# A change to a kernel

A Trainium2 kernel in Tile. Each change is traced through the code before it is run; then its result is given, and at the end why.

## The inputs

From the reference program:

~~~python
kernel_name = 'mk_xattn_seq_d2_seqx_r4_93c8c7'
~~~

The reference program's inputs, by name, type and shape:

~~~text
x: float32 [4, 512, 320]
ctx_768: float32 [4, 1601, 192]
L0_xattn_n1_g: float32 [320]
L0_xattn_n1_b: float32 [320]
L0_xattn_q1: float32 [320, 320]
L0_xattn_k1: float32 [320, 320]
L0_xattn_v1: float32 [320, 320]
L0_xattn_o1_w: float32 [320, 320]
L0_xattn_o1_b: float32 [320]
L0_xattn_n2_g: float32 [320]
L0_xattn_n2_b: float32 [320]
L0_xattn_q2: float32 [320, 320]
L0_xattn_k2: float32 [192, 320]
L0_xattn_v2: float32 [192, 320]
L0_xattn_o2_w: float32 [320, 320]
L0_xattn_o2_b: float32 [320]
L0_xattn_n3_g: float32 [320]
L0_xattn_n3_b: float32 [320]
L0_xattn_ff_w1: float32 [320, 2560]
L0_xattn_ff_b1: float32 [2560]
L0_xattn_ff_w2: float32 [1280, 320]
L0_xattn_ff_b2: float32 [320]
L1_xattn_n1_g: float32 [320]
L1_xattn_n1_b: float32 [320]
L1_xattn_q1: float32 [320, 320]
L1_xattn_k1: float32 [320, 320]
L1_xattn_v1: float32 [320, 320]
L1_xattn_o1_w: float32 [320, 320]
L1_xattn_o1_b: float32 [320]
L1_xattn_n2_g: float32 [320]
L1_xattn_n2_b: float32 [320]
L1_xattn_q2: float32 [320, 320]
L1_xattn_k2: float32 [192, 320]
L1_xattn_v2: float32 [192, 320]
L1_xattn_o2_w: float32 [320, 320]
L1_xattn_o2_b: float32 [320]
L1_xattn_n3_g: float32 [320]
L1_xattn_n3_b: float32 [320]
L1_xattn_ff_w1: float32 [320, 2560]
L1_xattn_ff_b1: float32 [2560]
L1_xattn_ff_w2: float32 [1280, 320]
L1_xattn_ff_b2: float32 [320]
~~~

## The kernel

This version passes the check below. Parts that the changes do not touch are left out, as marked.

~~~python
from collections import deque
from contextlib import ExitStack
import concourse.bass as bass
import concourse.tile as tile
from concourse import mybir
from concourse.masks import make_identity
from concourse._compat import with_exitstack
F32 = mybir.dt.float32
I32 = mybir.dt.int32
AF = mybir.ActivationFunctionType
ALU = mybir.AluOpType
AX = mybir.AxisListType
PSUM = bass.MemoryType.PSUM
B, N, D = 4, 512, 320
S2, CTX = 1601, 192
H, DH = 20, 16
FF = 4 * D
L = 2
EPS = 1e-5
P = 128
NQ = N // P
G, HG = 5, 4
GD = HG * DH
SLOT = 32
GT = GD // SLOT
HEAD = [0, 2, 1, 3]
AUG = [DH, DH, 0, 0]
VW = DH + 1
NC2 = (S2 + P - 1) // P
DK = [(0, 0, 112), (1, 112, 112), (2, 224, 96)]
CK = [(0, 0, 96), (1, 96, 96)]
NHC = FF // P
PARTS = [(0, 2 * HG), (2 * HG, H)]
FK = [(0, 0, P), (1, P, P)]
REST = D - 2 * P
NAMES = (
    "n1_g n1_b q1 k1 v1 o1_w o1_b n2_g n2_b q2 k2 v2 o2_w o2_b n3_g n3_b ff_w1 ff_b1 ff_w2 ff_b2"
).split()
def slices(n, k):
    out, at = [], 0
    for i in range(k):
        w = n // k + (i < n % k)
        out.append((at, w))
        at += w
    return out
@with_exitstack
def kernel_body(ctx: ExitStack, tc: tile.TileContext, x, context, ws, out):
    nc = tc.nc
    dma = nc.sync.dma_start
    const = ctx.enter_context(tc.tile_pool(name="const", bufs=1))
    wpool = ctx.enter_context(tc.tile_pool(name="weights", bufs=1))
    one = ctx.enter_context(tc.tile_pool(name="one", bufs=1))
    two = ctx.enter_context(tc.tile_pool(name="two", bufs=2))
    three = ctx.enter_context(tc.tile_pool(name="three", bufs=3))
    prs = ctx.enter_context(tc.tile_pool(name="prs", bufs=8))
    dram = ctx.enter_context(tc.tile_pool(name="dram", bufs=1, space=bass.MemoryType.DRAM))
    ps_st = ctx.enter_context(tc.tile_pool(name="ps_st", bufs=3, space=PSUM))
    ps_m = ctx.enter_context(tc.tile_pool(name="ps_m", bufs=4, space=PSUM))
    ps_av = ctx.enter_context(tc.tile_pool(name="ps_av", bufs=1, space=PSUM))
    ctx.enter_context(tc.manual_schedule())
    ident = const.tile([P, P], F32, name="ident")
    make_identity(nc, ident)
    slots = ident.rearrange("p (j s) -> p j s", s=SLOT)
    keep, ones = [], []
    for b in range(2):
        k, o = (const.tile([P, 1], F32, name=f"{n}{b}") for n in ("keep", "ones"))
        nc.vector.tensor_reduce(k, slots[:, :, b * DH : (b + 1) * DH], AX.XY, ALU.add)
        nc.vector.tensor_reduce(o, slots[:, :, AUG[2 * b]], AX.X, ALU.add)
        keep.append(k)
        ones.append(o)
    vals = const.tile([P, NC2, H, VW], F32, name="vals")
    nc.gpsimd.memset(vals, 1.0)
    nmax = []
    for i in range(2):
        m = const.tile([P, NQ, HG, SLOT], F32, name=f"nmax{i}")
        nc.gpsimd.memset(m, 0.0)
        nmax.append(m)
    kbuf = [const.tile([P, S2], F32, name=f"kT{i}") for i in range(3)]
    qbuf = [const.tile([P, N], F32, name=f"q{i}") for i in range(4)]
    fill = qbuf[3]
    nc.vector.memset(fill, 1.0)
    kept = []
    for b in range(2):
        k = const.tile([P, 1], F32, name=f"kept{b}")
        nc.vector.tensor_scalar(k, keep[b], DH**-0.5, None, ALU.mult)
        kept.append(k)
    zero = const.tile([P, 1], F32, name="zero")
    nc.vector.memset(zero, 0.0)
    av = ps_av.tile([P, N], F32, name="av")
    nc.vector.memset(av, 0.0)
    xs = [const.tile([P, NQ, D], F32, name=f"x{b}") for b in range(B)]
    def load_x(b):
        src = x[b].rearrange("(c p) d -> p c d", p=P)
        for t in range(NQ) if b == 0 else (slice(NQ),):
            dma(out=xs[b][:, t], in_=src[:, t])
    wq1, wk1, wv1, wq2, wo1, wo2 = (
        wpool.tile([P, 3, D], F32, name=n) for n in ("wq1", "wk1", "wv1", "wq2", "wo1", "wo2")
    )
    wk2, wv2 = (wpool.tile([P, 2, D], F32, name=n) for n in ("wk2", "wv2"))
    w1 = wpool.tile([P, 2, 2 * FF], F32, name="w1")
    w1r = wpool.tile([P, FF], F32, name="w1r")
    w2 = wpool.tile([P, NHC, D], F32, name="w2")
    b1 = wpool.tile([P, 2 * NHC], F32, name="b1")
    brow = [wpool.tile([P, D], F32, name=f"brow{i}") for i in range(2)]
    lng = [wpool.tile([P, 3], F32, name=f"lng{i}") for i in range(3)]
    lnb = [wpool.tile([P, 3], F32, name=f"lnb{i}") for i in range(3)]
    def load_rows(t, w, chunks):
        for k, at, n in chunks:
            dma(out=t[:n, k, :], in_=w[at : at + n, :])
    def load_columns(t, v, chunks):
        with nc.allow_non_contiguous_dma(reason="a vector's elements go to partitions"):
            for k, at, n in chunks:
                dma(out=t[:n, k : k + 1], in_=v[at : at + n].rearrange("(p o) -> p o", o=1))
    def load_row(t, v):
        dma(out=t, in_=v.rearrange("(o d) -> o d", o=1).to_broadcast([P, D]))
    def load_bias(l, i):
        if i > 2:
            l, i = l + 1, i - 3
        if l < L:
            load_row(brow[(3 * l + i) % 2], ws[l][("o1_b", "o2_b", "ff_b2")[i]])
    def load_norm(l, i):
        for t, v in ((lng[i], ws[l][f"n{i + 1}_g"]), (lnb[i], ws[l][f"n{i + 1}_b"])):
            load_columns(t, v, FK if i == 2 else DK)
            if i == 2:
                for half in range(2):
                    load_columns(t[half * REST :], v, [(2, 2 * P, REST)])
    def load_self(l):
        load_norm(l, 0)
        load_rows(wq1, ws[l]["q1"], DK)
        load_rows(wk1, ws[l]["k1"], DK)
        load_rows(wv1, ws[l]["v1"], DK)
        load_rows(wo1, ws[l]["o1_w"], DK)
    def load_cross(l):
        load_norm(l, 1)
        load_rows(wq2, ws[l]["q2"], DK)
        load_rows(wk2, ws[l]["k2"], CK)
        load_rows(wv2, ws[l]["v2"], CK)
        load_rows(wo2, ws[l]["o2_w"], DK)
    def load_ff(l):
        load_norm(l, 2)
        with nc.allow_non_contiguous_dma(reason="a vector's elements go to partitions"):
            dma(out=b1, in_=ws[l]["ff_b1"].rearrange("(c p) -> p c", p=P))
        load_rows(w1, ws[l]["ff_w1"], FK)
        for half in range(2):
            dma(
                out=w1r[half * REST : (half + 1) * REST, :],
                in_=ws[l]["ff_w1"][2 * P :, half * FF : (half + 1) * FF],
            )
        dma(out=w2, in_=ws[l]["ff_w2"].rearrange("(c p) f -> p c f", p=P))
    class Unit:
        def __init__(self, l, kind, b, g):
            self.l, self.kind, self.b, self.g = l, kind, b, g
            self.cross = kind == "cross"
            self.nkeys = S2 if self.cross else N
            self.nch = (self.nkeys + P - 1) // P
            self.kck = CK if self.cross else DK
            s = slices(self.nkeys, 8 if self.cross else 2)
            self.kpairs = [s[i : i + 2] for i in range(0, len(s), 2)]
            self.kmade = 0
            self.kwhen = []
            self.vmade = [0, 0]
            self.made = {"q": 0, "k": 0}
            self.scored = 0
            self.valued = 0
            self.steps = 2 * self.nch if kind != "ff" else 2 * NHC + NQ
            self.before = self.other = None
            self.early = False
            self.own = {}
            self.pairs = self.hT = self.q = self.kvT = None
    units = []
    for l in range(L):
        for kind in ("self", "cross"):
            for b in range(B):
                for g in range(G):
                    units.append(Unit(l, kind, b, g))
        for b in range(B):
            units.append(Unit(l, "ff", b, 0))
    at = 0
    for i, u in enumerate(units):
        u.i = i
        u.start = at
        at += u.steps
    attn = [u for u in units if u.kind != "ff"]
    for i, u in enumerate(attn):
        u.n = i
        u.before = attn[i - 1] if i else None
        u.m = (i % (2 * B * G)) % (B * G)
        u.early = u.cross and u.m == 0
        if u.m > (1 if u.cross else 2):
            u.other = attn[i - 3]
        u.kT = kbuf[(u.m + 1) % 3 if u.cross else 0]
        u.k0 = 0 if u.cross else u.m % 3 * N
        u.qbuf = qbuf[3 if u.early else i % 3]
    chains = {n: deque() for n in ("divide", "project", "norm", "context", "early", "proj", "values")}
    clock = {"round": 0, "credit": 0.0, "light": -1, "side": None, "odd": False}
    ALIKE = ("project", "early", "proj", "values")
    LIGHT = 0.01
    stage = [0] * B
    start = {"on": True, "both": False, "quad": False}
    def step_bank(shape, name):
        if start["on"] and not start["both"]:
            return ps_st.tile(shape, F32, tag="st", name=name)
        return ps_m.tile(shape, F32, tag="m", name=name)
    def warm(n):
        ps = step_bank([P, 512], "wps")
        for _ in range(n):
            nc.tensor.matmul(ps[:, : 4 * P], lhsT=ident, rhs=fill, start=True, stop=True)
    def yes():
        return True
    def add(chain, cost, f, due, ready=yes, soon=yes):
        chains[chain].append((cost if isinstance(cost, tuple) else (cost,), due, ready, soon, f))
    def late_by(n):
        if not clock["side"]:
            return 0
        cost = sum(chains[n][0][0])
        if clock["side"] == "self":
            return 3 if n not in ALIKE else 1 if cost < 0.85 else 0
        return 4 if n in ALIKE and cost < 0.7 else 0
    def pick():
        heads = [
            (q[0][1] + (late_by(n) if clock["odd"] else -late_by(n)), n)
            for n, q in chains.items()
            if q and q[0][2]() and q[0][3]() and (q[0][0][0] != LIGHT or clock["light"] < clock["round"])
        ]
        return min(heads)[1] if heads else None
    def run(chain):
        costs, _, ready, _, f = chains[chain].popleft()
        assert ready(), chain
        f()
        clock["credit"] -= sum(costs)
    def pace():
        todo = []
        for q in chains.values():
            due = 1 << 30
            for costs, d, *_ in reversed(q):
                due = min(due, d)
                todo.append((due, sum(costs)))
        most = total = 0.0
        for due, cost in sorted(todo):
            total += cost
            most = max(most, total / max(1, due - clock["round"]))
        return most
    def next_cost():
        name = pick()
        return None if name is None else sum(chains[name][0][0])
    def steps(odd, whole=False, spent=0.0):
        clock["credit"] = max(-2.0, min(4.0, clock["credit"] + pace()))
        clock["side"] = None if odd is None else "self" if whole else "cross"
        clock["odd"] = bool(odd)
        done = 1 if spent else 0
        while True:
            name = pick()
            if name is None:
                break
            cost = sum(chains[name][0][0])
            if cost >= 0.1:
                credit = clock["credit"]
                if odd is None:
                    enough = credit >= (3.0 if done else 0.5 * cost)
                elif odd:
                    enough = not done or credit >= (3.0 if done > 1 else 2.0)
                else:
                    enough = credit >= (3.0 if done > 1 else 1.5 if done else 0.5)
                if not enough:
                    break
                done += 1
            run(name)
            if cost == LIGHT:
                clock["light"] = clock["round"]
        clock["side"] = None
        clock["round"] += 1
    def until(test, name):
        while not test():
            assert chains[name], name
            run(name)
    def inverse_root(var):
        a, h, y, z = (two.tile([P, NQ], F32, tag=f"root{i}", name=f"root{i}") for i in range(4))
        nc.vector.tensor_scalar(a, var, EPS, None, ALU.add)
        nc.vector.tensor_scalar(
            z.bitcast(I32), a.bitcast(I32), 1, None, ALU.logical_shift_right
        )
        nc.vector.tensor_scalar(y.bitcast(I32), z.bitcast(I32), -1, 0x5F3759DF, ALU.mult, ALU.add)
        eng = nc.vector if start["on"] else nc.gpsimd
        eng.tensor_scalar(h, a, -0.5, None, ALU.mult)
        for _ in range(3):
            eng.tensor_tensor(z, y, y, ALU.mult)
            eng.tensor_tensor(z, z, h, ALU.mult)
            eng.tensor_scalar(z, z, 1.5, None, ALU.add)
            eng.tensor_tensor(y, y, z, ALU.mult)
        return y
    hn_used = []
    readers = []
    def may_overwrite():
        return len(readers) < 2 or readers[-2]()
    def add_norm(l, b, i, put, done, due):
        xb = xs[b]
        s = {}
        def stats(t):
            if t == 0:
                hn_used.append(b)
                s["mv"] = two.tile([P, NQ, 2], F32, tag="mv", name="mv")
            st = three.tile([P, 6], F32, tag="st6", name="st6")
            nc.vector.bn_stats(st, xb[:, t, :])
            nc.vector.bn_aggr(s["mv"][:, t, :], st)
        def root():
            s["rstd"] = inverse_root(s["mv"][:, :, 1])
            s["round"] = clock["round"]
        def normalise(t):
            if t == 0:
                s["hn"] = one.tile([P, NQ, D + REST], F32, tag="hn", name="hn")
            for to, at, n in ((0, 0, D), (D, D - REST, REST))[: 1 + i // 2]:
                nc.vector.tensor_scalar(
                    s["hn"][:, t, to : to + n], xb[:, t, at : at + n],
                    s["mv"][:, t, 0:1], s["rstd"][:, t : t + 1], ALU.subtract, ALU.mult,
                )
            s["round"] = clock["round"]
        def turn(k, at, n):
            if k == 0:
                s["hT"] = two.tile([P, 3, N], F32, tag="hT", name="hT")
                readers.append(done)
            ps = step_bank([P, N], "hps")
            n += REST if n == REST else 0
            for t in range(NQ):
                nc.tensor.transpose(ps[:n, t * P : (t + 1) * P], s["hn"][:, t, at : at + n], ident)
            if start["on"] and k == 1:
                nc.vector.tensor_scalar(
                    s["hT"][:n, k, :], ps[:n, :],
                    lng[i][:n, k : k + 1], lnb[i][:n, k : k + 1], ALU.mult, ALU.add,
                )
            else:
                nc.scalar.activation(
                    s["hT"][:n, k, :], ps[:n, :], AF.Identity,
                    bias=lnb[i][:n, k : k + 1], scale=lng[i][:n, k : k + 1],
                )
            for t in ((0,), (1,), (2, 3))[k]:
                nc.gpsimd.tensor_tensor(xb[:, t, :], xb[:, t, :], brow[(3 * l + i) % 2], ALU.add)
            if k == 2:
                hn_used.pop()
                put(s["hT"])
# ... lines 340 to 350 left out
        for k, at, n in (DK if i < 2 else FK + [(2, 2 * P, REST)]):
# ... lines 352 to 355 left out
    CGRP = [(c0, min(2, NC2 - c0)) for c0 in range(0, NC2, 2)]
    ctx_in = {}
    def load_context(b, i):
        c0, n = CGRP[i]
        t = two.tile([P, 2, CTX], F32, tag="ctxin", name="ctxin")
# ... lines 361 to 370 left out
    saved = [dram.tile([CK[0][2], 2, S2], F32, name=f"ctxT{b}") for b in range(B)]
    def add_context(l, b, put, due, free):
        s = {}
        def load():
            s["cT"] = one.tile([P, 2, S2], F32, tag="ctxT", name="ctxT")
            dma(out=s["cT"][: CK[0][2]], in_=saved[b])
            s["round"] = clock["round"]
# ... lines 378 to 381 left out
        def turn(i):
            if i == 0:
                s["cT"] = one.tile([P, 2, S2], F32, tag="ctxT", name="ctxT")
            c0, n = CGRP[i]
            t = ctx_in.pop((b, i))
            rows = min(S2, (c0 + n) * P) - c0 * P
            ps = step_bank([P, 2, 2 * P], "cps")
            for k, at, w in CK:
                for c in range(n):
                    r = min(P, rows - c * P)
                    nc.tensor.transpose(
                        ps[:w, k, c * P : c * P + r], t[:r, c, at : at + w], ident[:r, :r]
                    )
            w = CK[0][2]
            nc.scalar.copy(s["cT"][:w, :, c0 * P : c0 * P + rows], ps[:w, :, :rows])
            if i + 2 < len(CGRP):
                load_context(b, i + 2)
            if i + 1 == len(CGRP):
                put(s["cT"])
                dma(out=saved[b], in_=s["cT"][:w])
        for i in range(len(CGRP)):
            add("context", 0.58, lambda i=i: turn(i), due - 2 * (len(CGRP) - i), free if i == 0 else yes)
    def lead(u):
        if u.i == 0:
            return 0
        return units[u.i - (4 if u.early else 2 if u.m == 0 else 1)].start
    def tiles_of(n):
        return [(f, min(SLOT, n - f)) for f in range(0, n, SLOT)]
# ... lines 410 to 424 left out
    def add_proj(u):
# ... lines 426 to 428 left out
        tiles = [
            (
                i,
                slice((i * GT + f) * SLOT, (i * GT + f + 1) * SLOT),
                slice(u.g * GD + f * SLOT, u.g * GD + (f + 1) * SLOT),
            )
# ... lines 435 to 440 left out
            def free():
                return last is None or last.made["k"] == G and last.vmade[1] == last.nch
            if u.cross and not u.early:
                add_context(u.l, u.b, lambda t: u.own.update(kv=t), due - 4, free)
            def hold():
                until(lambda: "h" in u.own, "norm")
                if u.cross:
                    until(lambda: "kv" in u.own, "context")
                u.hT = u.own["h"]
                u.kvT = u.own.get("kv", u.own["h"])
            add(chain, 0.0, hold, due - 4, yes, lambda: "h" in u.own and (not u.cross or "kv" in u.own))
        parts = 2 if u.cross else 1
        def queries(part):
# ... lines 454 to 468 left out
            else:
                stage = two.tile([P, N // 2], F32, tag="stage", name="qst")
# ... lines 471 to 477 left out
        def keys(pair):
# ... lines 479 to 489 left out
            if u.i:
                stage = two.tile([P, N // 2], F32, tag="stage", name="kst")
# ... lines 492 to 506 left out
        for pair in u.kpairs:
            c0, w = pair[-1]
            chunks = (c0 + w + P - 1) // P
            def free(chunks=chunks):
                return u.other is None or u.other.scored >= min(chunks, u.other.nch)
            add(chain, (0.15 / len(u.kck) + w / 600,) * len(u.kck), lambda pair=pair: keys(pair), due + (c0 - w) // 300, free)
    def add_values(u):
        wv = wv2 if u.cross else wv1
        def values(i, cs):
            h0, h1 = PARTS[i]
            w = (h1 - h0) * DH
            ps = step_bank([P, 512], "vps")
            for c in cs:
                r = min(P, u.nkeys - c * P)
                at = (c - cs[0]) * w
                for k, _, n in u.kck:
                    for f, m in tiles_of(r):
                        nc.tensor.matmul(
                            ps[f : f + m, at : at + w],
                            lhsT=u.kvT[:n, k, c * P + f : c * P + f + m],
                            rhs=wv[:n, k, h0 * DH : h1 * DH],
                            start=(k == 0),
                            stop=(k == len(u.kck) - 1),
                        )
            m = len(cs)
            nc.scalar.copy(
                vals[:r, cs[0] : cs[0] + m, h0:h1, 0:DH],
                ps[:r, : m * w].rearrange("p (c h d) -> p c h d", c=m, d=DH),
            )
            u.vmade[i] += m
# ... lines 537 to 544 left out
                def free(c=cs[-1], user=user):
                    return u.kvT is not None and (user is None or user.valued > min(c, user.nch - 1))
# ... lines 547 to 550 left out
    def max_pairs(u):
        full = u.nkeys // 512
        rest = u.nkeys - full * 512
        ns = full + (1 if rest else 0)
        nm = nmax[u.n % 2]
        u.pm = two.tile([P, NQ, HG, ns], F32, tag="pm", name="pm") if ns > 1 else None
        def have(end):
            assert keys_of(u) >= end
        def max_bank(j):
            if start["both"] and j % 2 or start["quad"] and j == 1:
                return ps_st.tile([P, 512], F32, tag="st", name="sps")
            return ps_m.tile([P, 512], F32, tag="m", name="sps")
        def full_one(t, s, j):
            have((s + 1) * 512)
            ps = max_bank(j)
            nc.tensor.matmul(
                ps,
                lhsT=u.q[j * SLOT : (j + 1) * SLOT, t * P : (t + 1) * P],
                rhs=u.kT[j * SLOT : (j + 1) * SLOT, u.k0 + s * 512 : u.k0 + (s + 1) * 512],
                start=True,
                stop=True,
            )
            to = nm[:, t, j, AUG[j] : AUG[j] + 1] if ns == 1 else u.pm[:, t, j, s : s + 1]
            return lambda: nc.vector.tensor_reduce(to, ps, AX.X, ALU.max, negate=(ns == 1))
# ... lines 575 to 586 left out
            def reduce():
                for j, ps in zip(heads, pss):
                    nc.vector.tensor_reduce(
                        u.pm[:, :, j, full],
                        ps[:, : NQ * rest].rearrange("p (t w) -> p t w", w=rest),
                        AX.X,
                        ALU.max,
                    )
# ... lines 595 to 605 left out
    def max_reduce(u):
        nm = nmax[u.n % 2]
        if u.pm is not None:
            for js in (slice(0, 2), slice(2, 4)):
                nc.vector.tensor_reduce(nm[:, :, js, AUG[js.start]], u.pm[:, :, js, :], AX.X, ALU.max, negate=True)
    def max_end(u):
        nm = nmax[u.n % 2]
        ps = step_bank([P, N], "mps")
        for t in range(NQ):
            nc.tensor.transpose(
                ps[:, t * P : (t + 1) * P], nm[:, t, :, :].rearrange("p j s -> p (j s)"), ident
            )
        u.qT = two.tile([P, N], F32, tag="qT", name="qT")
        nc.vector.tensor_tensor(u.qT, ps, u.q, ALU.add)
    def add_finish(u):
        def divide():
            ps = step_bank([P, NQ * HG, SLOT], "dps")
            for t in range(NQ):
                nc.tensor.transpose(
                    ps[:, t * HG : (t + 1) * HG, :].rearrange("p j s -> p (j s)"), u.o[:, t * P : (t + 1) * P], ident
                )
            rd = two.tile([P, NQ * HG], F32, tag="rd", name="rd")
            nc.vector.reciprocal(rd, ps[:, :, DH])
            if u.g == 0:
                held["out"] = one.tile([P, NQ, D], F32, tag="on", name="on")
            u.on = held["out"]
            u.divided = clock["round"]
            nc.vector.tensor_tensor(
                u.on[:, :, u.g * GD : (u.g + 1) * GD].rearrange("p t (j d) -> p t j d", d=DH),
                ps[:, :, :DH].rearrange("p (t j) d -> p t j d", j=HG),
                rd.rearrange("p (t j o) -> p t j o", j=HG, o=1).to_broadcast([P, NQ, HG, DH]),
                ALU.mult,
            )
        def turn(k, at, n):
            if k == 0:
                held["outT"] = one.tile([P, 3, N], F32, tag="aT", name="aT")
            ps = step_bank([P, N], "aps")
            for t in range(NQ):
                nc.tensor.transpose(ps[:n, t * P : (t + 1) * P], u.on[:, t, at : at + n], ident)
            nc.scalar.copy(held["outT"][:n, k, :], ps[:n, :])
        def project(t, part):
            wo = wo2 if u.cross else wo1
            cols = slice(part * D // 2, (part + 1) * D // 2)
            ps = step_bank([P, 512], "ops")
            for k, at, n in DK:
                for f, m in tiles_of(P):
                    nc.tensor.matmul(
                        ps[f : f + m, : D // 2],
                        lhsT=held["outT"][:n, k, t * P + f : t * P + f + m],
                        rhs=wo[:n, k, cols],
                        start=(k == 0),
                        stop=(k == 2),
                    )
            nc.vector.tensor_tensor(xs[u.b][:, t, cols], ps[:, : D // 2], xs[u.b][:, t, cols], ALU.add)
        r = clock["round"]
        add("divide", 0.58, divide, r + 4, yes, lambda: clock["round"] > r)
        if u.g == G - 1:
            for k, at, n in DK:
                add(
                    "divide", 0.58, lambda k=k, at=at, n=n: turn(k, at, n), r + 6 + k,
                    lambda: not chains["project"],
                    lambda: clock["round"] > u.divided,
                )
            def end():
                now = clock["round"]
                for t in range(NQ):
                    for part in range(2):
                        add(
                            "project", (0.317,) * 3, lambda t=t, part=part: project(t, part),
                            now + 6 + u.nch * t + u.nch // 2 * part,
                        )
                add("project", 0.0, lambda: after(u), now + 6 + u.nch * NQ)
            add("divide", 0.0, end, r + 8)
    late = []
    def flush():
        for f in late:
            f()
        late.clear()
    def round_of(scores, maxima):
        then = [f() for f in scores] + [f() for f in maxima]
        for f in then:
            f()
    def main(u, give, nxt):
        pr = {}
        def score(c, j, pool=ps_st, tag="st"):
            r = min(P, u.nkeys - c * P)
            rows = slice(j * SLOT, (j + 1) * SLOT)
            st = pool.tile([P, N], F32, tag=tag, name="st")
            nc.tensor.matmul(
                st[:r, :], lhsT=u.kT[rows, u.k0 + c * P : u.k0 + c * P + r], rhs=u.qT[rows, :], start=True, stop=True
            )
            def exponential():
                p = prs.tile([P, N], F32, tag="pr", name="pr")
                nc.scalar.activation(p[:r], st[:r], AF.Exp)
                pr[c, j] = p
            return exponential
        def values(c):
            r = min(P, u.nkeys - c * P)
            if u.g in (0, 2):
                until(lambda: units[u.i - u.g].vmade[u.g // 2] > c, "values")
            for j, i in enumerate(HEAD):
                nc.tensor.matmul(
                    av[i * SLOT : i * SLOT + VW, :],
                    lhsT=vals[:r, c, u.g * HG + i, :],
                    rhs=pr.pop((c, j))[:r, :],
                    start=(c == 0),
                    stop=(c == u.nch - 1),
                )
            u.valued = c + 1
            if c == u.nch - 1:
                u.o = one.tile([P, N], F32, tag="o", name="o")
                nc.scalar.copy(u.o, av)
                add_finish(u)
        halves = 2 * u.nch
        for h in range(halves):
            c, odd = divmod(h, 2)
            rounds = []
            if nxt is None or nxt.kind == "ff":
                if not odd:
                    round_of(
                        [
                            lambda j=j, ring=ring: score(c, j, *ring)
                            for j, ring in zip(range(HG), ((ps_st, "st"), (ps_m, "m")) * 2)
                        ],
                        [],
                    )
            else:
                pair, rounds = give(h)
                round_of([lambda j=j: score(c, j) for j in ((2, 3) if odd else (0, 1))], pair)
            if odd:
                u.scored = c + 1
                late.append(lambda c=c: values(c))
            else:
                flush()
            ends = h == halves - 3 and nxt is not None and nxt.kind != "ff"
            if ends:
                max_end(nxt)
            if rounds or ends:
                clock["light"] = clock["round"]
            if odd:
                steps(True, not u.cross, 0.6 if ends else 0.0)
            start["quad"] = True
            for i, extra in enumerate(rounds):
                if i and next_cost() is not None:
                    run(pick())
                round_of([], extra)
            start["quad"] = False
            if h == halves - 4 and nxt is not None and nxt.kind != "ff":
                max_reduce(nxt)
                clock["light"] = clock["round"]
            if not odd:
                steps(False, not u.cross)
    ff_read = []
    norms = deque(u for u in units if u.g == 0)
    def add_norms(i):
        while norms and norms[0].i <= i + (1 if norms[0].kind == "ff" else 5):
            u = norms.popleft()
            if u.kind == "ff":
                add_norm(u.l, u.b, 2, lambda t, u=u: setattr(u, "hT", t), lambda u=u: u in ff_read, u.start - 4)
            else:
                def done(u=u):
                    return u.made["q"] == G and (u.cross or u.made["k"] == G and u.vmade[1] == u.nch)
                due = lead(u) - 8
                add_norm(u.l, u.b, int(u.cross), lambda t, u=u: u.own.update(h=t), done, due)
    def ff_main(u, give, nxt):
        done = 0
        def beside(room, n):
            nonlocal done
            if room:
                for extra in give(done, True)[1]:
                    round_of([], extra)
            done += n
            if done == u.steps - 1 and nxt is not None and nxt.kind != "ff":
                max_reduce(nxt)
                max_end(nxt)
            steps(None)
            for _ in range(n - 1):
                steps(None, spent=9.0)
        hc = one.tile([P, 6, N], F32, tag="ctxT", name="hid")
        hid = [hc[:, i, :] for i in range(6)]
        hid += [kbuf[1][:, i * N : (i + 1) * N] for i in range(3)] + [kbuf[2][:, :N]]
        rings = ((ps_st, "st"), (ps_m, "m"))
        def full(c, i):
            ps = rings[i][0].tile([P, 512], F32, tag=rings[i][1], name="fps")
            for k, at, n in FK:
                nc.tensor.matmul(
                    ps,
                    lhsT=w1[:, k, i * FF + c * P : i * FF + (c + 1) * P],
                    rhs=u.hT[:, k, :],
                    start=(k == 0),
                    stop=False,
                )
            return ps
        def rest(c, pss):
            for i, ps in enumerate(pss):
                rows = slice(i * REST, (i + 1) * REST)
                nc.tensor.matmul(
                    ps, lhsT=w1r[rows, c * P : (c + 1) * P], rhs=u.hT[rows, 2, :], start=False, stop=True
                )
        def gate(c, pss):
            gl = prs.tile([P, N], F32, tag="pr", name="gl")
            nc.scalar.activation(gl, pss[1], AF.Gelu, bias=b1[:, NHC + c : NHC + c + 1])
            nc.vector.scalar_tensor_tensor(hid[c], pss[0], b1[:, c : c + 1], gl, ALU.add, ALU.mult)
        for c in range(0, NHC, 2):
            beside(True, 2)
            pss = [[full(c, 0), full(c, 1)]]
            beside(False, 2)
            pss.append([full(c + 1, 0), full(c + 1, 1)])
            for i in range(2):
                rest(c + i, pss[i])
            for i in range(2):
                gate(c + i, pss[i])
        ff_read.append(u)
        for t in range(NQ):
            ps = ps_st.tile([P, 512], F32, tag="st", name="yps")
            for c in range(NHC):
# ... lines 822 to 827 left out
                )
            nc.vector.tensor_tensor(xs[u.b][:, t, :], ps[:, :D], xs[u.b][:, t, :], ALU.add)
            if u.l == L - 1:
                dma(out=out[u.b, t * P : (t + 1) * P, :], in_=xs[u.b][:, t, :])
            beside(True, 1)
        after(u)
    EARLY = 9
    def before(u):
        if u.kind == "cross" and u.g == 1 and u.b + 1 < B or u.kind == "self" and u.m == EARLY - 2:
            b = u.b + 1 if u.cross else 0
            if u.l == 0:
                load_context(b, 0)
                load_context(b, 1)
        if u.kind == "self" and u.m == EARLY:
            add_context(u.l, 0, lambda t: units[u.i - u.m + B * G].own.update(kv=t), u.start + 36, yes)
    def after(u):
        stage[u.b] += 1
        if u.b == B - 1:
            load_bias(u.l, ("self", "cross", "ff").index(u.kind) + 2)
        if u.b == B - 1 and u.l + 1 < L:
            {"self": load_self, "cross": load_cross, "ff": load_ff}[u.kind](u.l + 1)
    def left(v):
        return sum(map(len, v.pairs))
    def columns(v, pairs):
        full = v.nkeys // 512
        s = (full * NQ + bool(v.nkeys % 512) - len(pairs)) // NQ
        return min(v.nkeys, (s + 1) * 512)
    def keys_of(v):
        return sum(w for p in v.kpairs[: v.kmade] for _, w in p)
    def at_hand(v, pairs):
        if v.q is None or clock["round"] < v.qwhen + 3:
            return False
        for (c0, w), when in zip([p[-1] for p in v.kpairs], v.kwhen):
            if c0 + w >= columns(v, pairs):
                return clock["round"] >= when + 3
        return False
    def giver(u):
        ahead = []
        for v in units[u.i + 1 : u.i + 6]:
            if v.kind == "ff":
                break
            if v.i <= u.i + 2 and (v.i == u.i + 1 or u.kind != "ff") or v.early:
                ahead.append(v)
                if v.pairs is None:
                    v.pairs = max_pairs(v)
        owed = 0.0
        last = clock["round"]
        def give(h, alone=False):
            nonlocal owed, last
            rounds = []
            went = clock["round"] - last if alone else 1
            last = clock["round"]
            total = 0
            most = 0.0
            for v in ahead:
                total += left(v)
                rest = v.start - (7 if alone else 3) - clock["round"]
                if rest > 0:
                    most = max(most, (total - rest * (not alone)) / (2 * rest))
                if left(v) and (rest == 1 or alone and rest < 1):
                    owed = max(owed, 1.0 if alone and rest > -4 else (left(v) + 1) // 2)
            owed += most * went if total else 0.0
            while owed >= 1.0 and any(left(v) for v in ahead) and not (alone and rounds and rest > -4):
                hand = [v for v in ahead if left(v) and all(q and at_hand(v, q) for q in v.pairs)]
                if not hand and ahead[0].start - 3 - clock["round"] > 1:
                    break
                v = hand[0] if hand else next(v for v in ahead if left(v))
                for q in v.pairs:
                    if q:
                        until(lambda: v.q is not None and keys_of(v) >= columns(v, q), "early" if v.early else "proj")
                rounds.append([f for q in v.pairs if q for f in q.popleft()])
                owed -= 1.0
            owed = min(owed, 2.0)
            for v in ahead:
                mine = v.pairs[h % 2]
                if mine and not alone and at_hand(v, mine):
                    return mine.popleft(), rounds
            return [], rounds
        return give
    load_x(0)
    load_self(0)
    load_bias(0, 0)
    load_bias(0, 1)
    for b in range(1, B):
        load_x(b)
    load_cross(0)
    load_ff(0)
    add_norms(0)
    add_proj(units[0])
    warm(5)
    add_proj(units[1])
    until(lambda: not chains["proj"], "proj")
    add_values(units[0])
    add_proj(units[2])
    first = units[0]
    first.pairs = max_pairs(first)
    start["both"] = True
    while left(first):
        round_of([], first.pairs[0].popleft() + first.pairs[1].popleft())
        if left(first):
            run("values")
    run("proj")
    run("values")
    max_reduce(first)
    max_end(first)
    start["on"] = start["both"] = False
    run("proj")
    clock["credit"] = 0.0
    for i, u in enumerate(units):
        nxt = units[i + 1] if i + 1 < len(units) else None
        before(u)
        if u.kind == "ff":
            flush()
            until(lambda: u.hT is not None, "norm")
        add_norms(i)
        start["both"] = u.kind == "ff"
        for k in (3, 5):
            v = units[i + k] if i + k < len(units) else None
            if v is not None and v.kind != "ff" and v.early == (k == 5):
                add_proj(v)
# ... lines 948 to 950 left out
_INS = ["x", "ctx_768"] + [f"L{l}_xattn_{n}" for l in range(L) for n in NAMES]
def kernel(**inputs):
# ... lines 953 to 959 left out
    for name in _INS:
        a = _np.ascontiguousarray(inputs[name])
        arrays[f"in_{name}_dram"] = a
        args[name] = nc.dram_tensor(
            f"in_{name}_dram", a.shape, _mybir.dt.from_np(a.dtype), kind="ExternalInput"
        ).ap()
    y = nc.dram_tensor("out_0_dram", (B, N, D), F32, kind="ExternalOutput").ap()
    ws = [{n: args[f"L{l}_xattn_{n}"] for n in NAMES} for l in range(L)]
# ... lines 968 to 972 left out
~~~

## The check

Each version is built for the chip and then run in the instruction-level simulator with its race detector on. The run must end, and the outputs must be finite and agree with the reference within bounds. A version can fail by a data race, a semaphore race, a deadlock, NaN or inf, wrong values, a read of memory that it has not written, or a refusal by the build. The simulator fills memory that was never written with NaN and refuses most reads of bytes that still belong to an earlier tile. Tile gives a tile its slot at its first write; tiles of one tag take their slots in the order in which the code first writes them, while other ready work may be reordered; a deadlock over slots is found when the kernel is built.

## Change 1, to the kernel above

~~~diff
--- before.py
+++ after.py
@@ -54,9 +54,8 @@
     three = ctx.enter_context(tc.tile_pool(name="three", bufs=3))
     prs = ctx.enter_context(tc.tile_pool(name="prs", bufs=8))
     dram = ctx.enter_context(tc.tile_pool(name="dram", bufs=1, space=bass.MemoryType.DRAM))
-    ps_st = ctx.enter_context(tc.tile_pool(name="ps_st", bufs=3, space=PSUM))
+    ps_st = ctx.enter_context(tc.tile_pool(name="ps_st", bufs=4, space=PSUM))
     ps_m = ctx.enter_context(tc.tile_pool(name="ps_m", bufs=4, space=PSUM))
-    ps_av = ctx.enter_context(tc.tile_pool(name="ps_av", bufs=1, space=PSUM))
     ctx.enter_context(tc.manual_schedule())
     ident = const.tile([P, P], F32, name="ident")
     make_identity(nc, ident)
@@ -68,8 +67,9 @@
         nc.vector.tensor_reduce(o, slots[:, :, AUG[2 * b]], AX.X, ALU.add)
         keep.append(k)
         ones.append(o)
-    vals = const.tile([P, NC2, H, VW], F32, name="vals")
-    nc.gpsimd.memset(vals, 1.0)
+    columns_of = const.tile([P, NC2 * H * VW + SLOT - VW], F32, name="vals")
+    nc.gpsimd.memset(columns_of, 1.0)
+    vals = columns_of[:, : NC2 * H * VW].rearrange("p (c h w) -> p c h w", h=H, w=VW)
     nmax = []
     for i in range(2):
         m = const.tile([P, NQ, HG, SLOT], F32, name=f"nmax{i}")
@@ -86,16 +86,13 @@
         kept.append(k)
     zero = const.tile([P, 1], F32, name="zero")
     nc.vector.memset(zero, 0.0)
-    av = ps_av.tile([P, N], F32, name="av")
-    nc.vector.memset(av, 0.0)
     xs = [const.tile([P, NQ, D], F32, name=f"x{b}") for b in range(B)]
     def load_x(b):
         src = x[b].rearrange("(c p) d -> p c d", p=P)
         for t in range(NQ) if b == 0 else (slice(NQ),):
             dma(out=xs[b][:, t], in_=src[:, t])
-    wq1, wk1, wv1, wq2, wo1, wo2 = (
-        wpool.tile([P, 3, D], F32, name=n) for n in ("wq1", "wk1", "wv1", "wq2", "wo1", "wo2")
-    )
+    wq1, wk1, wv1, wq2 = (wpool.tile([P, 3, D], F32, name=n) for n in ("wq1", "wk1", "wv1", "wq2"))
+    wo = wpool.tile([P, 3, D], F32, name="wo")
     wk2, wv2 = (wpool.tile([P, 2, D], F32, name=n) for n in ("wk2", "wv2"))
     w1 = wpool.tile([P, 2, 2 * FF], F32, name="w1")
     w1r = wpool.tile([P, FF], F32, name="w1r")
@@ -129,13 +126,13 @@
         load_rows(wq1, ws[l]["q1"], DK)
         load_rows(wk1, ws[l]["k1"], DK)
         load_rows(wv1, ws[l]["v1"], DK)
-        load_rows(wo1, ws[l]["o1_w"], DK)
+    def load_out(l, name):
+        load_rows(wo, ws[l][name], DK)
     def load_cross(l):
         load_norm(l, 1)
         load_rows(wq2, ws[l]["q2"], DK)
         load_rows(wk2, ws[l]["k2"], CK)
         load_rows(wv2, ws[l]["v2"], CK)
-        load_rows(wo2, ws[l]["o2_w"], DK)
     def load_ff(l):
         load_norm(l, 2)
         with nc.allow_non_contiguous_dma(reason="a vector's elements go to partitions"):
@@ -192,7 +189,7 @@
         u.k0 = 0 if u.cross else u.m % 3 * N
         u.qbuf = qbuf[3 if u.early else i % 3]
     chains = {n: deque() for n in ("divide", "project", "norm", "context", "early", "proj", "values")}
-    clock = {"round": 0, "credit": 0.0, "light": -1, "side": None, "odd": False}
+    clock = {"round": 0, "credit": 0.0, "lights": 0, "tiles": None}
     ALIKE = ("project", "early", "proj", "values")
     LIGHT = 0.01
     stage = [0] * B
@@ -210,17 +207,14 @@
     def add(chain, cost, f, due, ready=yes, soon=yes):
         chains[chain].append((cost if isinstance(cost, tuple) else (cost,), due, ready, soon, f))
     def late_by(n):
-        if not clock["side"]:
+        if clock["tiles"] is None or chains[n][0][0][0] == LIGHT:
             return 0
-        cost = sum(chains[n][0][0])
-        if clock["side"] == "self":
-            return 3 if n not in ALIKE else 1 if cost < 0.85 else 0
-        return 4 if n in ALIKE and cost < 0.7 else 0
+        return 0 if (n in ALIKE) == clock["tiles"] else 3
     def pick():
         heads = [
-            (q[0][1] + (late_by(n) if clock["odd"] else -late_by(n)), n)
+            (q[0][1] + late_by(n), n)
             for n, q in chains.items()
-            if q and q[0][2]() and q[0][3]() and (q[0][0][0] != LIGHT or clock["light"] < clock["round"])
+            if q and q[0][2]() and q[0][3]() and (q[0][0][0] != LIGHT or clock["lights"])
         ]
         return min(heads)[1] if heads else None
     def run(chain):
@@ -243,32 +237,31 @@
     def next_cost():
         name = pick()
         return None if name is None else sum(chains[name][0][0])
-    def steps(odd, whole=False, spent=0.0):
+    def tick():
+        clock["round"] += 1
         clock["credit"] = max(-2.0, min(4.0, clock["credit"] + pace()))
-        clock["side"] = None if odd is None else "self" if whole else "cross"
-        clock["odd"] = bool(odd)
-        done = 1 if spent else 0
+    def steps(beside, lights=1):
+        tick()
+        clock["lights"] = lights
+        clock["tiles"] = True if beside is None else None
+        done = 0
         while True:
             name = pick()
             if name is None:
                 break
             cost = sum(chains[name][0][0])
             if cost >= 0.1:
-                credit = clock["credit"]
-                if odd is None:
-                    enough = credit >= (3.0 if done else 0.5 * cost)
-                elif odd:
-                    enough = not done or credit >= (3.0 if done > 1 else 2.0)
-                else:
-                    enough = credit >= (3.0 if done > 1 else 1.5 if done else 0.5)
-                if not enough:
+                share = (0.5, 3.0) if beside else (9.0, 9.0) if beside is False else (0.5, 0.75, 1.5)
+                least = cost * share[done] if done < len(share) else 3.0
+                if clock["credit"] < (3.0 if beside is False else least):
                     break
                 done += 1
+                if clock["tiles"] is not None:
+                    clock["tiles"] = name in ALIKE
             run(name)
             if cost == LIGHT:
-                clock["light"] = clock["round"]
-        clock["side"] = None
-        clock["round"] += 1
+                clock["lights"] -= 1
+        clock["tiles"] = None
     def until(test, name):
         while not test():
             assert chains[name], name
@@ -644,7 +637,6 @@
                 nc.tensor.transpose(ps[:n, t * P : (t + 1) * P], u.on[:, t, at : at + n], ident)
             nc.scalar.copy(held["outT"][:n, k, :], ps[:n, :])
         def project(t, part):
-            wo = wo2 if u.cross else wo1
             cols = slice(part * D // 2, (part + 1) * D // 2)
             ps = step_bank([P, 512], "ops")
             for k, at, n in DK:
@@ -658,11 +650,11 @@
                     )
             nc.vector.tensor_tensor(xs[u.b][:, t, cols], ps[:, : D // 2], xs[u.b][:, t, cols], ALU.add)
         r = clock["round"]
-        add("divide", 0.58, divide, r + 4, yes, lambda: clock["round"] > r)
+        add("divide", 0.58, divide, r + 6, yes, lambda: clock["round"] >= r + 2)
         if u.g == G - 1:
             for k, at, n in DK:
                 add(
-                    "divide", 0.58, lambda k=k, at=at, n=n: turn(k, at, n), r + 6 + k,
+                    "divide", 0.58, lambda k=k, at=at, n=n: turn(k, at, n), r + 8 + k,
                     lambda: not chains["project"],
                     lambda: clock["round"] > u.divided,
                 )
@@ -675,7 +667,7 @@
                             now + 6 + u.nch * t + u.nch // 2 * part,
                         )
                 add("project", 0.0, lambda: after(u), now + 6 + u.nch * NQ)
-            add("divide", 0.0, end, r + 8)
+            add("divide", 0.0, end, r + 10)
     late = []
     def flush():
         for f in late:
@@ -699,62 +691,65 @@
                 nc.scalar.activation(p[:r], st[:r], AF.Exp)
                 pr[c, j] = p
             return exponential
+        last = nxt is None or nxt.kind == "ff"
         def values(c):
             r = min(P, u.nkeys - c * P)
             if u.g in (0, 2):
                 until(lambda: units[u.i - u.g].vmade[u.g // 2] > c, "values")
+            ps = ps_st.tile([P, N], F32, tag="st", name="av")
             for j, i in enumerate(HEAD):
+                head = (c * H + u.g * HG + i) * VW
                 nc.tensor.matmul(
-                    av[i * SLOT : i * SLOT + VW, :],
-                    lhsT=vals[:r, c, u.g * HG + i, :],
+                    ps[i * SLOT : (i + 1) * SLOT, :],
+                    lhsT=columns_of[:r, head : head + SLOT],
                     rhs=pr.pop((c, j))[:r, :],
-                    start=(c == 0),
-                    stop=(c == u.nch - 1),
+                    start=True,
+                    stop=True,
                 )
             u.valued = c + 1
+            if c == 0:
+                u.o = two.tile([P, N], F32, tag="o", name="o")
+                (nc.vector.tensor_copy if last else nc.scalar.copy)(u.o, ps)
+            elif last:
+                nc.vector.tensor_tensor(u.o, ps, u.o, ALU.add)
+            else:
+                vo = prs.tile([P, N], F32, tag="pr", name="vo")
+                nc.scalar.copy(vo, ps)
+                nc.gpsimd.tensor_tensor(u.o, u.o, vo, ALU.add)
             if c == u.nch - 1:
-                u.o = one.tile([P, N], F32, tag="o", name="o")
-                nc.scalar.copy(u.o, av)
                 add_finish(u)
-        halves = 2 * u.nch
-        for h in range(halves):
-            c, odd = divmod(h, 2)
-            rounds = []
-            if nxt is None or nxt.kind == "ff":
-                if not odd:
-                    round_of(
-                        [
-                            lambda j=j, ring=ring: score(c, j, *ring)
-                            for j, ring in zip(range(HG), ((ps_st, "st"), (ps_m, "m")) * 2)
-                        ],
-                        [],
-                    )
+        for c in range(u.nch):
+            extra = []
+            if last:
+                round_of(
+                    [
+                        lambda j=j, ring=ring: score(c, j, *ring)
+                        for j, ring in zip(range(HG), ((ps_st, "st"), (ps_m, "m")) * 2)
+                    ],
+                    [],
+                )
+                tick()
             else:
-                pair, rounds = give(h)
-                round_of([lambda j=j: score(c, j) for j in ((2, 3) if odd else (0, 1))], pair)
-            if odd:
-                u.scored = c + 1
-                late.append(lambda c=c: values(c))
-            else:
-                flush()
-            ends = h == halves - 3 and nxt is not None and nxt.kind != "ff"
-            if ends:
+                for odd in range(2):
+                    if odd:
+                        tick()
+                    pair, rounds = give(2 * c + odd)
+                    extra += rounds
+                    round_of([lambda j=j: score(c, j) for j in ((2, 3) if odd else (0, 1))], pair)
+            u.scored = c + 1
+            if not last and c == u.nch - 1:
                 max_end(nxt)
-            if rounds or ends:
-                clock["light"] = clock["round"]
-            if odd:
-                steps(True, not u.cross, 0.6 if ends else 0.0)
+            flush()
+            late.append(lambda c=c: values(c))
+            steps(None, 1 if extra or c == u.nch - 1 else 2)
             start["quad"] = True
-            for i, extra in enumerate(rounds):
+            for i, e in enumerate(extra):
                 if i and next_cost() is not None:
                     run(pick())
-                round_of([], extra)
+                round_of([], e)
             start["quad"] = False
-            if h == halves - 4 and nxt is not None and nxt.kind != "ff":
+            if not last and c == u.nch - 2:
                 max_reduce(nxt)
-                clock["light"] = clock["round"]
-            if not odd:
-                steps(False, not u.cross)
     ff_read = []
     norms = deque(u for u in units if u.g == 0)
     def add_norms(i):
@@ -778,9 +773,9 @@
             if done == u.steps - 1 and nxt is not None and nxt.kind != "ff":
                 max_reduce(nxt)
                 max_end(nxt)
-            steps(None)
+            steps(True)
             for _ in range(n - 1):
-                steps(None, spent=9.0)
+                steps(False)
         hc = one.tile([P, 6, N], F32, tag="ctxT", name="hid")
         hid = [hc[:, i, :] for i in range(6)]
         hid += [kbuf[1][:, i * N : (i + 1) * N] for i in range(3)] + [kbuf[2][:, :N]]
@@ -846,6 +841,10 @@
             load_bias(u.l, ("self", "cross", "ff").index(u.kind) + 2)
         if u.b == B - 1 and u.l + 1 < L:
             {"self": load_self, "cross": load_cross, "ff": load_ff}[u.kind](u.l + 1)
+        if u.b == B - 1 and u.kind == "self":
+            load_out(u.l, "o2_w")
+        if u.b == B - 1 and u.kind == "cross" and u.l + 1 < L:
+            load_out(u.l + 1, "o1_w")
     def left(v):
         return sum(map(len, v.pairs))
     def columns(v, pairs):
@@ -881,7 +880,7 @@
             most = 0.0
             for v in ahead:
                 total += left(v)
-                rest = v.start - (7 if alone else 3) - clock["round"]
+                rest = v.start - (7 if alone else 2) - clock["round"]
                 if rest > 0:
                     most = max(most, (total - rest * (not alone)) / (2 * rest))
                 if left(v) and (rest == 1 or alone and rest < 1):
@@ -889,7 +888,7 @@
             owed += most * went if total else 0.0
             while owed >= 1.0 and any(left(v) for v in ahead) and not (alone and rounds and rest > -4):
                 hand = [v for v in ahead if left(v) and all(q and at_hand(v, q) for q in v.pairs)]
-                if not hand and ahead[0].start - 3 - clock["round"] > 1:
+                if not hand and ahead[0].start - 2 - clock["round"] > 1:
                     break
                 v = hand[0] if hand else next(v for v in ahead if left(v))
                 for q in v.pairs:
@@ -906,6 +905,7 @@
         return give
     load_x(0)
     load_self(0)
+    load_out(0, "o1_w")
     load_bias(0, 0)
     load_bias(0, 1)
     for b in range(1, B):
~~~

### Trace

1. The diff, hunk by hunk.
- Pools: `ps_st` goes from 3 to 4 bufs, `ps_av` is removed. PSUM banks.
- `vals` becomes a view of a flat tile `columns_of` with `SLOT - VW` extra columns.
- `av` and its memset are removed.
- `wo1`, `wo2` merge into one tile `wo`, and `load_out` fills it.
- `clock`, `late_by`, `pick`, `tick`, `steps`: new trace-time pacing.
- `project` reads the shared `wo`.
- `add_finish`: later due rounds, `soon` becomes `round >= r + 2`.
- `values`: a fresh "st" tile per chunk, 32-column `lhsT`, single matmuls, a sum in SBUF in `u.o` (pool `two`, tag "o") through `vo` (tag "pr").
- The main loop runs per chunk. `max_end`, `max_reduce` and `flush` move.
- `ff_main`: `steps(True)`, `steps(False)`.
- `after`: reloads `wo`. `give`: 3 becomes 2. Prologue: `load_out(0, "o1_w")`.

2. PSUM space. Each "st" and "m" tile is 512 fp32, one bank. Before 3 + 4 + 1 = 8, after 4 + 4 = 8. It fits.

3. SBUF space, bytes per partition. `wo2` leaves: 3·320·4 = 3840. Tag "o" goes from one slot of 2048 to two: +2048. `columns_of` adds 15·4 = 60. `vo` is [P, N] fp32, the size of the "pr" slots. The net is about −1700, so the total shrinks.

4. Bounds of `columns_of[:r, head : head + SLOT]`. NC2 = 13, H = 20, VW = 17, so the width is 4420 + 15 = 4435. First trip c=0, g=0, i=0: columns 0..32. Middle c=6, g=2, i=1: (120+8+1)·17 = 2193..2225. Last c=12, g=4, i=3: (240+16+3)·17 = 4403..4435, exactly the width. `nc.gpsimd.memset(columns_of, 1.0)` covers every column before any read. On the tail chunk r = 1601 − 1536 = 65, and only rows `:r` are read.

5. What do the 15 extra columns produce? Output partitions i·32+17 to i·32+31 receive the next head's values (or the 1.0 padding) times the probabilities. Those columns hold 1.0 or values already made, all finite. For g=1, i=3 the spill reads head 8, which belongs to `PARTS[1]` and may not yet be made. The read is tracked on the same tile and the content is finite either way. `divide` transposes all of `u.o` but uses only `ps[:, :, DH]` and `ps[:, :, :DH]`. Slot column 16 is still the ones column of head i, the denominator. The spill rows are discarded.

6. Is all of the "av" tile written before `copy(u.o, ps)`? HEAD = [0,2,1,3] gives partitions 0–31, 64–95, 32–63, 96–127, each over all 512 columns. This is why the removed memset is not needed. Each matmul has `start=True, stop=True`. The Trainium skill, "PSUM — Partial Sum Buffer", states that a first matmul clears bits only in the quadrants it writes and that different column tiles may use one bank together. The four are column tiles with the operands at partition 0, so they are the same row tile. No clash follows.

7. Engine legality. `nc.gpsimd.tensor_tensor(u.o, u.o, vo, ...)` has SBUF operands only, all from partition 0. `nc.vector.tensor_tensor(u.o, ps, u.o, ...)` has one PSUM input, the allowed count. The copy, the adds on `u.o` and the transposes in `divide` are read-after-write on one tile, across ScalarE, GpSimd and TensorE (VectorE and TensorE when `last`), and Tile tracks them. Sum for self, nch=4: copy at c=0, adds at c=1,2,3, then `add_finish`.

8. Closure capture. `late.append(lambda c=c: values(c))` follows `flush()`, so `values(nch-1)` of a unit runs in the next unit's first `flush`. `last`, `pr` and `u` are locals of the earlier `main` call and keep that unit's values. Before an "ff" unit the outer `flush()` runs it. `u.g in (0, 2)` waits on `vmade` as before.

9. Slots of "pr", 8 bufs. Trip c: exponentials write (c,0..3) while (c−1,0..3) are live, which makes 8. Then `values(c-1)` reads the older four in matmuls, and `vo` needs a ninth slot. Does that wait close a cycle? The matmuls need only a "st" slot and the four older tiles. The score tiles in "st" are released by exponentials that already hold slots. After the matmuls four slots free and `vo` takes one. Trip c+1: (c,0..3) and `vo` are live, three exponentials get slots, and the fourth waits for the GpSimd add, which depends only on earlier instructions. No cycle arises.

10. Slots of "st", 4 bufs. Trip c allocates four score tiles, one more with `start["quad"]`, then "av". Every score tile has its reader emitted in the same `round_of`, and "av" has its copy emitted at once. In the `last` case two scores go to "st" and two to "m". In `ff_main` "st" holds two `fps` tiles across `beside(False, 2)`, now with one more slot than before. Each wait points backwards in the trace.

11. Slots of "o", 2 bufs. `o` of unit k+2 is first written in the flush at c=1 of unit k+2. `divide(k)` was added in the flush at c=0 of unit k+1, round r, due r+6, eligible from r+2. For self units, 8 rounds each, the limit is r+10. `late_by` adds at most 3 to its priority, and `pace` raises credit as the due round nears, since it divides by `max(1, due - round)`. With `done` = 0 the step needs credit 0.29 only. So `divide(k)` is emitted before the slot is needed, by pacing rather than by a guard. A miss could be a deadlock found in the build.

12. Shared `wo`. `load_out(u.l, "o2_w")` runs in `after(u)` for b = 3, which is the last entry of the "project" chain for that unit, after its eight projections. The chain is first in, first out, so cross projections are added and run after it. The `turn` steps also need `not chains["project"]`. Layer 0: o1 in the prologue, o2 after self b=3, layer 1 o1 after cross b=3, o2 after self b=3. Each DMA is a tracked write after the last read.

13. `max_reduce(nxt)` and `max_end(nxt)`. Are all pairs drained first? `u.start − nxt.start` spans 2·nch rounds and each trip ticks twice. At the odd `give` of c = nch−2 the round is start−3 relative to `nxt`, so `rest = v.start - 2 - round` = 1. Then `owed = (left(v)+1)//2`, and each round pops both queues. The extras run before `max_reduce`, and `max_end` comes one trip later, before `nxt` scores read `qT`. The old code hit rest = 1 at h = halves−4 with offset 3, and the move of `max_reduce` to after the odd `give` of c = nch−2, one half later, accounts for the shift to 2. `ff_main` still advances n rounds per `beside`. The bodies of `max_pairs`, `add_proj`, `add_values`, `add_norm` and `add_context` are partly left out, so their `ready` guards under the new pacing cannot be fully traced.

14. Weighing. No printed line gives a certain fault. The possible ones, in order: a slot deadlock on "o" or an assertion from the changed pacing, both at build. The riskiest new access is the 32-wide read at 4403..4435, closed by `NC2 * H * VW + SLOT - VW` and the memset. The forecast is that this version passes.

Verdict before the run: it passes the check (chance of passing: 72 in 100).

### Result

The version passed the check. It also gave the right result on a Trainium2 chip.

## Why change 1 passed

A near version read memory that it had not written, or went out of bounds:

~~~text
RuntimeError: Attempt to read data for psum tensor av_567 (id: 49) accessed memory that's potentially conflicting with
  - st_539 (line 684, id: 41)
~~~

From that version to this one:

~~~diff
--- before.py
+++ after.py
@@ -68,6 +68,7 @@
         keep.append(k)
         ones.append(o)
-    vals = const.tile([P, NC2, H, VW], F32, name="vals")
-    nc.gpsimd.memset(vals, 1.0)
+    columns_of = const.tile([P, NC2 * H * VW + SLOT - VW], F32, name="vals")
+    nc.gpsimd.memset(columns_of, 1.0)
+    vals = columns_of[:, : NC2 * H * VW].rearrange("p (c h w) -> p c h w", h=H, w=VW)
     nmax = []
     for i in range(2):
@@ -698,7 +699,8 @@
             ps = ps_st.tile([P, N], F32, tag="st", name="av")
             for j, i in enumerate(HEAD):
+                head = (c * H + u.g * HG + i) * VW
                 nc.tensor.matmul(
-                    ps[i * SLOT : i * SLOT + VW, :],
-                    lhsT=vals[:r, c, u.g * HG + i, :],
+                    ps[i * SLOT : (i + 1) * SLOT, :],
+                    lhsT=columns_of[:r, head : head + SLOT],
                     rhs=pr.pop((c, j))[:r, :],
                     start=True,
~~~

The most fragile place is the new per-chunk tile `ps_st.tile([P, N], F32, tag="st", name="av")`. It takes a slot that an earlier "st" tile used, and it is then read whole by `nc.scalar.copy(vo, ps)` or the copy or add into `u.o`. The check's rule is that most reads of bytes still belonging to an earlier tile are refused.

The near version wrote `ps[i * SLOT : i * SLOT + VW, :]`, 17 of each 32 partitions. That is 68 written, with 60 still owned by the slot's earlier tile. The message names this pair: a read of `av_567` conflicting with `st_539`. It does not name the reading instruction, but every read of that tile in `values`, copy or add, takes it whole. In the original kernel the same 17-row write was protected by a private bank, `ps_av`, and `nc.vector.memset(av, 0.0)`. The change removes both.

This version writes `ps[i * SLOT : (i + 1) * SLOT, :]` from `columns_of[:r, head : head + SLOT]`, so four matmuls cover all 128 partitions. The last slice, 4403 to 4435, fits `NC2 * H * VW + SLOT - VW` = 4435, all of it set by the memset. `divide` uses only slot columns 0 to 16. The near version on a chip: not run.

The trace in hindsight. The forecast was right. Step 6 decided it: four 32-partition writes replace the removed memset. Steps 4 and 5 closed bounds and finiteness. Step 14 ranked the wide read as riskiest, while the near run points at step 6's coverage.

Step 13 is false in "`u.start − nxt.start` spans 2·nch rounds". That difference is −2·nch, and the span is `nxt.start − u.start`.

Step 10 is false in two details. The `flush()` that allocates "av" comes before `start["quad"] = True`, so the extra "st" tile of a quad round follows "av" instead of preceding it. In `ff_main`, `full(c, 0)` takes "st" and `full(c, 1)` takes "m", so "st" holds one `fps` tile across `beside(False, 2)`, not two. Neither detail changes the step's conclusion, since each of these waits still points backwards.

Step 11 rested on a pacing estimate. Step 13 rested on the left-out body of `max_pairs` and on the round counter being aligned with `u.start`. The pass settles the step 14 doubts for these shapes: no slot deadlock on "o" and no pacing assertion.

To carry over. When a PSUM tile moves from a private, memset bank into a rotating pool tag, check that the new tile's own writes cover every partition and column that its later copy reads. If the operand is widened for this, check the last slice against the tile's width and its initial fill.
